# A change to a kernel

A Trainium2 kernel in raw Bass. Each change is traced through the code before it is run; then its result is given, and at the end why.

## The inputs

From the reference program:

~~~python
kernel_name = 'mk_recurrent_d1_jaxref_r8_78caa7'
~~~

The reference program's inputs, by name, type and shape:

~~~text
L0_attn_hidden_states: float32 [2, 1024, 512]
L0_attn_in_proj_w: float32 [10304, 512]
L0_attn_conv_weight: float32 [6144, 4]
L0_attn_conv_bias: float32 [6144]
L0_attn_dt_bias: float32 [64]
L0_attn_A_log: float32 [64]
L0_attn_D: float32 [64]
L0_attn_norm_weight: float32 [4096]
L0_attn_out_proj_w: float32 [512, 4096]
L0_ffn_lora_A: float32 [8, 16, 512]
L0_ffn_lora_B: float32 [8, 512, 16]
L0_ffn_W: float32 [512, 512]
L0_ffn_bias: float32 [512]
L0_ffn_lora_weights: float32 [8]
~~~

## The kernel

This version passes the check below. Parts that the changes do not touch are left out, as marked.

~~~python
from contextlib import ExitStack
import concourse.bass as bass
from concourse import mybir
F32 = mybir.dt.float32
F32R = mybir.dt.float32r
ALU = mybir.AluOpType
ACT = mybir.ActivationFunctionType
P = 128
BATCH, SEQ, DM = 2, 1024, 512
HEADS, HD, NS, GROUPS, TAPS = 64, 64, 128, 8, 4
INNER = HEADS * HD
GC = INNER // GROUPS
GH = HEADS // GROUPS
CONV = INNER + 2 * GROUPS * NS
KT = DM // P
XT = GC // P
MT = XT + 2
BLK = 512
NCH = SEQ // P
CPB = BLK // P
NBLK = SEQ // BLK
LORA_N, LORA_R = 8, 16
LORA_SCALE = 32 / 16
EPS = 1e-5
A_LOG_MAX = 88.7
EXP_ZERO = -200.0
NB = GROUPS * NBLK * BATCH
N = NB * CPB
TOK = BATCH * NCH
DRAIN = 2
CONV_AT, GATE_AT = 14, 20
STEPS = GATE_AT + CPB + 2
TURN = N // 2 - NCH + 1
class Waits:
    def __init__(self, engine):
        self.engine, self.passed = engine, {}
    def wait_ge(self, sem, n):
        if n > self.passed.get(sem.name, 0):
            self.passed[sem.name] = n
            self.engine.wait_ge(sem, n)
def batch(i):
    return i // (NCH * GROUPS)
def group(i):
    return i // NCH
def inner(i):
    return (NCH - 1) * (i // NCH) + min(i % NCH, NCH - 2) + 1
def later(i):
    return (NCH - 1) * (i // NCH) + i % NCH
def gated(i):
    return range(i + CPB - 1, min(i + CPB, N)) if i > 0 else ()
def linear_at(s):
    return s - 4 if 0 <= s - 4 < TOK else None
def decayed(i):
    return (NCH - 2) * (i // NCH) + min(i % NCH, NCH - 3) + 1
def tile_order(nb):
    return (1, 0, 3, 2, 5, 4) if nb == NB // 2 else tuple(range(MT))
def conv_no(nb, m):
    return nb * MT + tile_order(nb).index(m)
def conv_early(i):
    nb, r = i // CPB + 1, i % CPB
    return nb * MT + 2 * r - 1 if r and nb < NB else None
def conv_late(i):
    nb, r = i // CPB + 1, i % CPB
    return nb * MT + 2 * r if r < CPB - 1 and nb < NB else None
def taps_done(k):
    return (TAPS - 1) * (k + 1)
def tile_of(k):
    nb, at = divmod(k, MT)
    m = tile_order(nb)[at]
    g, blk = nb // NBLK % GROUPS, nb % NBLK
    return nb, m, blk, g * MT + m
def finished(i):
    u = i - DRAIN
    return u // (NCH * GROUPS) * NCH + u % NCH if u >= 0 and group(u) % GROUPS == GROUPS - 1 else None
def apart(f):
    return f >= NCH and f % 2 == 1
def landings(f):
    return sum(apart(k) == apart(f) for k in range(f + 1))
def heads_bc(ap, n=HD):
    return ap.unsqueeze(2).to_broadcast([P, GH, n])
def by_head(ap):
    return ap.rearrange("p (h c) -> p h c", h=GH)
def build(nc, hidden, w_in_t, conv_w, conv_b, dt_bias, a_log, d_skip, norm_w, w_out_t,
          lora_a, lora_b_t, w_ffn_t, ffn_bias, lora_w, out):
    ctx = ExitStack()
    with ctx:
        def sb(name, shape, dt=F32):
            return ctx.enter_context(nc.sbuf_tensor(name, shape, dt))
        def sem(name):
            return ctx.enter_context(nc.semaphore("s_" + name))
        decays_d = nc.dram_tensor("decays_d", [BATCH, NCH, HEADS, P], F32).ap()
        totals_d = nc.dram_tensor("totals_d", [BATCH, NCH, HEADS], F32).ap()
        prefix_d = nc.dram_tensor("prefix_d", [P, NCH, P], F32).ap()
        rows_d = nc.dram_tensor("rows_d", [BATCH, NCH, HEADS, P], F32).ap()
        ffn_d = nc.dram_tensor("ffn_d", [BATCH, NCH, P, DM], F32).ap()
        xn_d = nc.dram_tensor("xn_d", [2, NCH, P, KT, P], F32).ap()
# ... lines 97 to 113 left out
        xw = sb("xw", [P, GC])
        b_tok = sb("b_tok", [P, NS])
        last = sb("last", [P, GH, 1])
        square = sb("square", [P, GC])
        square_sum = sb("square_sum", [P, P])
        sgate = sb("sgate", [P, CPB, CPB, P])
        cpre = [sb(f"cpre{i}", [P, GH, P]) for i in range(2)]
# ... lines 121 to 127 left out
        eye8 = sb("eye8", [P, GH, P])
        ones = sb("ones", [P, 1])
        convw_sb = sb("convw_sb", [P, CONV // P, TAPS])
        convb_sb = sb("convb_sb", [P, CONV // P, 1])
# ... lines 132 to 144 left out
        def bank(name):
            return ctx.enter_context(nc.psum_tensor(name, [P, 512], F32))
        ps_conv = [bank(f"ps_conv{i}") for i in range(2)]
        turned_x, ps_g = bank("turned_x"), bank("ps_g")
        ps_gate, ps_out, ps_y, ps_s = bank("ps_gate"), bank("ps_out"), bank("ps_y"), bank("ps_s")
        turned = [turned_x, ps_g]
        S = {name: sem(name) for name in """
            lora_par par eye loraw lora_b stat mv var half rstd norm turn_x hi lo
            wffn landed_ffn landed_dt mm_ffn ffn_wl ffn_wh ffn_lo biased ffn_copy ffn_act landed_bias ffn_st0 ffn_st1 ffn_st2 ffn_st3
            nega mm_dt z absz e u negc lnu ru cru dt da dexp zero estart dstart pfx mm_pt pt
# ... lines 155 to 157 left out
            hi_out lo_out
            mm_conv tap0 tail edge_in edge_sum taps silu
            landed_decay0 landed_decay1 landed_decay2
            landed_rows0 landed_rows1 st_rows10 st_rows11 st_rows00 st_rows01
            mm_t dtx scan last xw mm_bt b_tok mm_g M skip cpre mm_gate sgate mm_in mm_u
            y state sdec square sum1 sum2 mm_ssq var2 rstd2 yg hi2 lo2 mm_out osum
            landed_io landed_io_apart st_xn0 st_xn1 st_xn2 st_xn3 landed_xn0 landed_xn1 fin1 fin2 last_out stored
            """.split()}
# ... lines 166 to 185 left out
        def in_cols(a, n):
            return w_in_t[:, a:a + n].rearrange("(t p) c -> p t c", p=P)
        def staged(at, cols):
            return stage[at][:, 0:KT * cols].rearrange("p (t c) -> p t c", t=KT)
        def token(t):
            return 1 - t // NCH, t % NCH
# ... lines 192 to 194 left out
        def gate_slot(k):
            return sgate[:, k % CPB, :, :] if k // CPB % 2 == 0 else sgate[:, :, k % CPB, :]
        def gate_bank(k):
            return ps_y if k < CPB and k % 2 == 0 else ps_gate
        def gate_of(m):
            return sgate[:, :, m % CPB, :] if m // CPB % 2 == 0 else sgate[:, m % CPB, :, :]
        def last_rooms(f):
            if apart(f):
                return stage[1][:, 0:DM], stage[1][:, DM:2 * DM], S["landed_io_apart"]
            return io[:, :], x_again[:, :], S["landed_io"]
        def turns(ps):
            return ps[:, :].rearrange("p (t c) -> p t c", t=KT)
        def chunk_cols(c):
            return slice(c * P, (c + 1) * P)
        def block_cols(c):
            return chunk_cols(c % CPB)
        RATES = [(1, 0), (1, 1), (0, 0), (0, 1)]
        def rate_rooms(q):
            b, j = RATES[q]
            if j == 0:
                return [decay[1][:, 0:BLK], decay[1][:, BLK:], decay[2][:, 0:BLK], decay[2][:, BLK:]]
            if b == 0:
                return [out_sum[:, c, :] for c in range(CPB, NCH)]
            return [io[:, :], x_again[:, :], prefix_dt[:, CPB:, :].rearrange("p c i -> p (c i)"), square[:, :]]
        def rate_part(s):
            return [(q, s - at) for q, at in ((0, 4), (1, 9), (2, 13), (3, 17)) if 0 <= s - at < 7]
        def part_of(q, n):
            rest = (3, 3, 6, 5)[q]
            return n if n < rest else n - 1 if rest < n < 7 else None
        block = ctx.enter_context(nc.Block())
        @block.sync
        def _(e):
            w = Waits(e)
            def norm_fetch(t):
                b, c = token(t)
                if t >= NCH:
                    w.wait_ge(S["turn_x"], t - NCH + 1)
                e.dma_start(out_sum[:, c, :], hidden[b, c * P:(c + 1) * P, :]).then_inc(landed_x[c], 16)
            def rate_store(q):
                b, j = RATES[q]
                es = rate_rooms(q)[1]
                w.wait_ge(S["estart"], q + 1)
                e.dma_start(decays_d[b, j * CPB:(j + 1) * CPB].rearrange("c h i -> h c i"),
                            es[0:HEADS, :].rearrange("h (c i) -> h c i", i=P)).then_inc(st_decays[b, j], 16)
# ... lines 239 to 256 left out
            def rate(q, part):
                if part == 4:
                    rate_store(q)
                if part == 5:
                    rate_totals(q)
            def fetch_conv_x(g):
                at = 0 if g == 0 else 1
                if g > 0:
                    w.wait_ge(S["hi_cbc"], KT * g)
                    w.wait_ge(S["lo_cbc"], KT * g)
                e.dma_start(staged(at, GC), in_cols(INNER + g % GROUPS * GC, GC)).then_inc(landed_stage[at], 16)
            def fetch_conv_bc(g):
                if g > 0:
                    w.wait_ge(S["hi_cx"], KT * (g + 1))
                    w.wait_ge(S["lo_cx"], KT * (g + 1))
                for i in range(2):
                    e.dma_start(staged(1, 2 * NS)[:, :, i * NS:(i + 1) * NS],
                                in_cols(2 * INNER + (i * GROUPS + g % GROUPS) * NS, NS)).then_inc(landed_stage[1], 16)
            def fetch_gate(g):
                if g == 0:
                    w.wait_ge(S["hi_cx"], KT)
                    w.wait_ge(S["lo_cx"], KT)
                else:
                    w.wait_ge(S["hi_out"], XT * g)
                    w.wait_ge(S["lo_out"], XT * g)
                e.dma_start(staged(0, GC), in_cols(g % GROUPS * GC, GC)).then_inc(landed_stage[0], 16)
            def fetch_out(g):
                w.wait_ge(S["hi_gate"], XT * (g + 1))
                w.wait_ge(S["lo_gate"], XT * (g + 1))
                e.dma_start(staged(0, DM), w_out_t[g % GROUPS * GC:(g % GROUPS + 1) * GC, :].rearrange(
                    "(t p) c -> p t c", p=P)).then_inc(landed_stage[0], 16)
            def fetch_decays(i):
                b, c = batch(i), i % NCH
                w.wait_ge(S["mm_in"], i - 2)
                if i in (1, 2):
                    w.wait_ge(S["mm_pt"], 3)
                    w.wait_ge(S["dstart"], 3)
                    w.wait_ge(st_rows[0, 0], 16)
                w.wait_ge(st_decays[b, c // CPB], 16)
                g = group(i) % GROUPS
                e.dma_start(decay[i % 3][:, :], decays_d[b, c, g * GH:(g + 1) * GH, :].rearrange(
                    "h i -> (h i)").partition_broadcast(P)).then_inc(landed_decay[i % 3], 16)
            def fetch_rows(i):
                b, c, k, g = batch(i), i % NCH, later(i) - 1, group(i) % GROUPS
                w.wait_ge(S["mm_in"], i - 1)
                w.wait_ge(st_rows[b, c // CPB], 16)
                e.dma_start(cpre[k % 2][:, :, :].rearrange("p h i -> p (h i)"),
                            rows_d[b, c, g * GH:(g + 1) * GH, :].rearrange("h i -> (h i)").partition_broadcast(P)
                            ).then_inc(landed_rows[k % 2], 16)
            def keep_normed(c):
                w.wait_ge(S["hi"], c + 1)
                w.wait_ge(S["lo"], c + 1)
                w.wait_ge(st_xn[c % CPB], 32 if c >= CPB else 0)
                for part, xn in enumerate((xn_hi, xn_lo)):
                    e.dma_start(xn_d[part, c], xn[:, :, chunk_cols(c)].bitcast(F32)).then_inc(st_xn[c % CPB], 16)
            def fetch_normed(c):
                w.wait_ge(S["mm_gate"], N // 2 - NCH + (c // CPB + 1) * CPB)
                w.wait_ge(S["mm_conv"], (NB // 2 - NBLK + 1 + c // CPB) * MT)
                w.wait_ge(st_xn[c % CPB], 64)
                for part, xn in enumerate((xn_hi, xn_lo)):
                    e.dma_start(xn[:, :, chunk_cols(c)].bitcast(F32), xn_d[part, c]).then_inc(landed_xn[c // CPB], 16)
            def reload_prefix(i):
                c = i - TURN
                w.wait_ge(S["dtx"], i)
                w.wait_ge(S["last"], inner(i - 1))
                w.wait_ge(S["sdec"], decayed(i - 2))
                w.wait_ge(st_prefix[c // CPB], 16)
                e.dma_start(prefix_dt[:, c, :], prefix_d[:, c, :]).then_inc(landed_prefix[c], 16)
                w.wait_ge(st_totals[1, c // CPB], 16)
                e.dma_start(total_bc[:, c * HEADS:(c + 1) * HEADS],
                            totals_d[1, c].partition_broadcast(P)).then_inc(landed_prefix[c], 16)
            def fetch_last(f):
# ... lines 329 to 341 left out
                for st in ffn_st:
                    w.wait_ge(st, 16 * TOK // CPB)
                factor, addend, landed = last_rooms(f)
                e.dma_start(factor, ffn_d[b, c]).then_inc(landed, 16)
                e.dma_start(addend, hidden[b, c * P:(c + 1) * P, :]).then_inc(landed, 16)
            def store(f):
                b, c = f // NCH, f % NCH
                w.wait_ge(S["fin2"], f + 1)
                w.wait_ge(S["osum"], N if f == TOK - 1 else 0)
                e.dma_start(out[b, c * P:(c + 1) * P, :], out_sum[:, c, :]).then_inc(S["stored"], 16)
            norm_fetch(0)
# ... lines 353 to 386 left out
            for i in range(N + DRAIN):
# ... lines 388 to 405 left out
                if i < N and left:
# ... lines 407 to 412 left out
                    if at == 6:
                        fetch_out(g + 1)
            store(TOK - 1)
            w.wait_ge(S["stored"], 16 * TOK)
            for b, j in RATES:
                w.wait_ge(st_decays[b, j], 16)
                w.wait_ge(st_totals[b, j], 16)
                w.wait_ge(st_rows[b, j], 16)
            for st in ffn_st:
                w.wait_ge(st, 16 * TOK // CPB)
            for j in range(NBLK):
                w.wait_ge(st_prefix[j], 16)
        @block.scalar
        def _(e):
            w = Waits(e)
            def split_hi(hi, raw, tiles, done):
                for t in tiles:
                    e.activation(hi[:, t, :], raw[:, t, :], ACT.Copy).then_inc(done, 1)
            def split_gate(g, tiles):
                w.wait_ge(landed_stage[0], 32 + 32 * g)
                for t in tiles:
                    w.wait_ge(S["mm_gate"], NCH * g - CPB + t + 1 if g > 0 else 0)
                    e.activation(wgate_hi[:, :, chunk_cols(t)], staged(0, GC)[:, :, chunk_cols(t)],
                                 ACT.Copy).then_inc(S["hi_gate"], 1)
            def split_conv_x(g, tiles):
                if g == 0:
                    w.wait_ge(landed_stage[0], 16)
                else:
                    w.wait_ge(landed_stage[1], 48 * g)
                    w.wait_ge(S["mm_conv"], (2 * g - 1) * MT + XT)
                split_hi(wconv_hi[:, :, 0:GC], staged(0 if g == 0 else 1, GC), tiles, S["hi_cx"])
            def split_conv_bc(g, tiles):
                w.wait_ge(landed_stage[1], 32 + 48 * g)
                if g > 0:
                    w.wait_ge(S["mm_conv"], 2 * g * MT)
                split_hi(wconv_hi[:, :, GC:], staged(1, 2 * NS), tiles, S["hi_cbc"])
            def conv(k):
                nb, m, blk, tile = tile_of(k)
                ps, acc = ps_conv[k % 2], xc[nb % 2][:, m, :]
                tap = convw_sb[:, tile, TAPS - 1:TAPS]
                w.wait_ge(S["mm_conv"], k + 1)
                if blk == 0:
                    w.wait_ge(S["edge_sum"], (TAPS - 1) * (nb // NBLK))
                    e.activation(tails[:, m, :], ps[:, BLK - TAPS + 1:], ACT.Copy).then_inc(S["tail"], 1)
                w.wait_ge(S["par"], 128)
                if nb == 0:
                    w.wait_ge(S["ffn_wh"], KT)
                    w.wait_ge(S["ffn_lo"], KT)
                elif nb == 1:
                    w.wait_ge(S["biased"], TOK)
                else:
                    w.wait_ge(S["mm_in"], CPB * (nb - 1))
                    w.wait_ge(S["skip"], CPB * (nb - 1))
                first = 0
                if blk:
                    first = TAPS - 1
                    w.wait_ge(S["edge_sum"], (TAPS - 1) * (nb // NBLK + 1))
                    for c in range(first):
                        e.activation(acc[:, c:c + 1], ps[:, c:c + 1], ACT.Identity, bias=edge[:, m, c:c + 1], scale=tap)
                e.activation(acc[:, first:], ps[:, first:], ACT.Identity, bias=convb_sb[:, tile, 0:1],
                             scale=tap).then_inc(S["tap0"], 1)
            def silu(k):
                nb, m, blk, tile = tile_of(k)
                w.wait_ge(S["taps"], taps_done(k))
                e.activation(xc[nb % 2][:, m, :], xc[nb % 2][:, m, :], ACT.Silu).then_inc(S["silu"], 1)
            def rate(q, part):
                b, j = RATES[q]
                zs, es, us, ds = rate_rooms(q)
                if part == 0:
# ... lines 482 to 485 left out
                    if q == 3:
                        w.wait_ge(S["turn_x"], TOK)
                    w.wait_ge(S["z"], q)
                    e.activation(zs, ps_out[:, :], ACT.Identity,
# ... lines 490 to 512 left out
            def norm_hi(t):
                b, c = token(t)
                ps = turned[t % 2]
                w.wait_ge(S["turn_x"], t + 1)
                if t >= NCH:
                    w.wait_ge(S["mm_dt"], 1 + c // CPB)
                    w.wait_ge(st_xn[c % CPB], 32 if c < CPB else 64)
                e.activation(xn_hi[:, :, chunk_cols(c)], turns(ps), ACT.Copy).then_inc(S["hi"], 1)
            e.dma_start(loraw_sb[:, :], lora_w).then_inc(S["lora_par"], 16)
            for dst, src in [(dtb_sb[0:HEADS, :], dt_bias), (dtb_sb[HEADS:P, :], dt_bias),
# ... lines 523 to 526 left out
            def gate_silu(k):
                w.wait_ge(S["mm_gate"], k + 1)
                w.wait_ge(S["yg"], k - CPB + 1 if k >= CPB else 0)
                if k < CPB:
                    w.wait_ge(ffn_st[k], 16 * TOK // CPB)
                e.activation(gate_slot(k), turns(gate_bank(k)), ACT.Silu).then_inc(S["sgate"], 1)
            for s in range(STEPS):
                if 1 <= s <= TOK:
                    norm_hi(s - 1)
                if s == 3:
# ... lines 537 to 561 left out
                for k in {0: (0, 1, 2), 1: (3,), 2: (4, 5)}.get(s - GATE_AT, ()):
                    silu(k)
                if 5 <= s < 5 + KT:
                    split_conv_x(0, [s - 5])
# ... lines 566 to 572 left out
            for i in range(N + DRAIN):
# ... lines 574 to 578 left out
                if 0 <= m < N and conv_late(m) is not None:
                    silu(conv_late(m))
                if i < N and at == 1:
                    w.wait_ge(S["scaled"], XT * (g + 1))
                    w.wait_ge(S["mm_ffn"], KT + TOK)
                    w.wait_ge(S["mm_out"], NCH * g)
                    split_hi(wout_hi, staged(0, DM), range(XT), S["hi_out"])
                if i < N and at < NCH - 1:
                    w.wait_ge(S["mm_bt"], inner(i))
                    w.wait_ge(S["mm_u"], inner(i) - 1)
                    e.activation(b_tok[:, :], ps_g[:, 0:P], ACT.Copy).then_inc(S["b_tok"], 1)
                if u >= 0:
                    w.wait_ge(S["mm_ssq"], u + 1)
                    w.wait_ge(S["rstd2"], u - 1)
                    w.wait_ge(S["half"], 2)
                    if i < N and at < NCH - 1:
                        w.wait_ge(S["mm_bt"], inner(i))
                    e.activation(mean_square[:, u % 2:u % 2 + 1], ps_g[:, 2 * P:2 * P + 1], ACT.Identity, bias=eps[:, :],
                                 scale=1.0 / GC).then_inc(S["var2"], 1)
                if 0 <= m < N:
                    w.wait_ge(S["y"], m + 1)
# ... lines 600 to 614 left out
                if i < N:
# ... lines 616 to 630 left out
                    if conv_early(i) is not None:
                        silu(conv_early(i))
                f = finished(i)
                if f is not None:
# ... lines 635 to 638 left out
        def _(e):
            w = Waits(e)
            def stats_of(t):
                b, c = token(t)
                w.wait_ge(landed_x[c], 16 * (t // NCH + 1))
                e.bn_stats(stats[:, c % 2, :], out_sum[:, c, :]).then_inc(S["stat"], 1)
                w.wait_ge(S["stat"], t + 1)
                w.wait_ge(S["norm"], t - NCH + 1)
                e.bn_aggr(mean_var[:, c, :], stats[:, c % 2, :]).then_inc(S["mv"], 1)
                w.wait_ge(S["mv"], t + 1)
                e.tensor_scalar(rstd[:, c:c + 1], mean_var[:, c, 1:2], EPS, None, ALU.add).then_inc(S["var"], 1)
            def norm_apply(t):
                b, c = token(t)
                buf = out_sum[:, c, :]
                w.wait_ge(S["rstd"], t + 1)
                e.tensor_scalar(buf, buf, mean_var[:, c, 0:1], rstd[:, c:c + 1], ALU.subtract,
                                ALU.mult).then_inc(S["norm"], 1)
            def norm_lo(t):
                b, c = token(t)
                cols = chunk_cols(c)
                ps = turned[t % 2]
                w.wait_ge(S["hi"], t + 1)
                if t >= NCH:
                    w.wait_ge(S["mm_dt"], 1 + c // CPB)
                    w.wait_ge(st_xn[c % CPB], 32 if c < CPB else 64)
                e.tensor_tensor(xn_lo[:, :, cols], turns(ps), xn_hi[:, :, cols].bitcast(F32),
                                ALU.subtract).then_inc(S["lo"], 1)
            def taps(k):
                nb, m, blk, tile = tile_of(k)
                ps, acc = ps_conv[k % 2], xc[nb % 2][:, m, :]
                w.wait_ge(S["tap0"], k + 1)
                for d in range(1, TAPS):
                    w.wait_ge(S["taps"], taps_done(k - 1) + d - 1 if d > 1 else 0)
                    e.scalar_tensor_tensor(acc[:, d:], ps[:, 0:BLK - d], convw_sb[:, tile, TAPS - 1 - d:TAPS - d],
                                           acc[:, d:], ALU.mult, ALU.add).then_inc(S["taps"], 1)
            def rate(q, part):
# ... lines 675 to 677 left out
                def starts(buf):
                    return buf.rearrange("p (c i) -> p c i", i=P)[heads, :, 0:1]
# ... lines 680 to 689 left out
                elif part == 3:
# ... lines 691 to 695 left out
                    w.wait_ge(S["dt"], 2 * q + 1)
                    e.scalar_tensor_tensor(ds, zs, 0.0, ds, ALU.max, ALU.add).then_inc(S["dt"], 1)
                    w.wait_ge(S["dt"], 2 * q + 2)
                    w.wait_ge(S["nega"], 3)
                    e.tensor_scalar(us, ds, nega_sb[:, 0:1], EXP_ZERO, ALU.mult, ALU.max).then_inc(S["da"], 1)
                elif part == 4:
                    e.memset(zs, 0.0).then_inc(S["zero"], 1)
# ... lines 703 to 711 left out
            for s in range(STEPS):
                if s < TOK:
                    stats_of(s)
                if 1 <= s <= TOK:
                    norm_apply(s - 1)
                if 2 <= s <= TOK + 1:
                    norm_lo(s - 2)
                if s == 1:
# ... lines 720 to 744 left out
            def fin(f, sums):
                acc = out_sum[:, f % NCH, :]
                factor, addend, _ = last_rooms(f)
                w.wait_ge(S["osum"], sums)
                w.wait_ge(S["ffn_act"], f + 1)
                e.tensor_tensor(acc, acc, factor, ALU.mult).then_inc(S["fin1"], 1)
                w.wait_ge(S["fin1"], f + 1)
                w.wait_ge(S["fin2"], f)
                e.tensor_tensor(acc, acc, addend, ALU.add).then_inc(S["fin2"], 1)
            for i in range(N + DRAIN):
# ... lines 755 to 758 left out
                if i < N:
# ... lines 760 to 774 left out
                                         ALU.mult, ALU.add).then_inc(S["scan"], 1)
                    if c < NCH - 1:
                        w.wait_ge(S["scan"], i + 1)
                        w.wait_ge(S["xw"], inner(i) - 1)
                        e.tensor_tensor(last[:, :, :], by_head(d[:, :])[:, :, P - 1:P], step_size.unsqueeze(2),
                                        ALU.mult).then_inc(S["last"], 1)
                        w.wait_ge(S["last"], inner(i))
                        w.wait_ge(S["biased"], TOK)
                        w.wait_ge(S["mm_u"], inner(i) - 1)
                        e.tensor_tensor(by_head(xw[:, :]), by_head(turned_x[:, :]),
                                        last[:, :, :].to_broadcast([P, GH, HD]), ALU.mult).then_inc(S["xw"], 1)
                if 0 <= m < N:
                    w.wait_ge(S["mm_in"], m + 1)
                    w.wait_ge(S["skip"], m + 1)
                    e.tensor_tensor(ps_y[:, :], ps_y[:, :], skip[:, :], ALU.add).then_inc(S["y"], 1)
                if 0 <= m < N and cm < NCH - 1:
                    new = state[(group(m) + cm) % 2]
                    w.wait_ge(S["mm_u"], inner(m))
                    w.wait_ge(S["sdec"], decayed(m - 1) if m > 0 else 0)
                    if cm > 0:
                        e.tensor_tensor(new[:, :], ps_s[:, :], new[:, :], ALU.add).then_inc(S["state"], 1)
                    else:
                        w.wait_ge(S["mm_in"], m - 1)
                        e.tensor_copy(new[:, :], ps_s[:, :]).then_inc(S["state"], 1)
                if 0 <= m < N:
                    w.wait_ge(S["square"], m + 1)
                    w.wait_ge(S["sgate"], m // CPB * CPB + CPB)
                    e.tensor_tensor(turns(ps_y), turns(ps_y), gate_of(m), ALU.mult).then_inc(S["yg"], 1)
                if u >= 0:
                    acc, scale = out_sum[:, u % NCH, :], rstd_col[:, u % 2:u % 2 + 1]
                    if u < N - 1:
                        w.wait_ge(S["mm_out"], u + 1)
                        w.wait_ge(S["rstd2"], u + 1)
                    if group(u) % GROUPS == 0:
                        if batch(u) > 0:
                            w.wait_ge(S["stored"], 16 * (u % NCH + 1))
                        e.tensor_scalar(acc, ps_out[:, :], scale, None, ALU.mult).then_inc(S["osum"], 1)
                    elif u == N - 1:
                        factor = last_rooms(TOK - 1)[0]
                        fin(TOK - 1, u - NCH + 1)
                        w.wait_ge(S["mm_out"], u + 1)
                        w.wait_ge(S["rstd2"], u + 1)
                        e.scalar_tensor_tensor(factor, ps_out[:, :], scale, factor, ALU.mult,
                                               ALU.mult).then_inc(S["last_out"], 1)
                        w.wait_ge(S["last_out"], 1)
                        w.wait_ge(S["fin2"], TOK)
                        e.tensor_tensor(acc, acc, factor, ALU.add).then_inc(S["osum"], 1)
                    else:
                        w.wait_ge(S["osum"], u - NCH + 1)
                        e.scalar_tensor_tensor(acc, ps_out[:, :], scale, acc, ALU.mult, ALU.add).then_inc(S["osum"], 1)
                if 0 <= m < N:
                    w.wait_ge(S["hi2"], m + 1)
                    w.wait_ge(S["mm_out"], m)
                    e.tensor_tensor(ynt_lo[:, :, :], turns(ps_y), ynt_hi[:, :, :].bitcast(F32),
                                    ALU.subtract).then_inc(S["lo2"], 1)
                if u == N - 2:
                    fin(TOK - 2, u + 1)
                if i < N and conv_early(i) is not None:
                    taps(conv_early(i))
                if i < N:
                    w.wait_ge(S["scan"], i + 1)
                    w.wait_ge(S["mm_g"], i + 1)
                    w.wait_ge(S["last"], inner(i))
                    e.tensor_tensor(by_head(d[:, :]), by_head(d[:, :]),
                                    ps_g[:, P:2 * P].unsqueeze(1).to_broadcast([P, GH, P]),
                                    ALU.mult).then_inc(S["M"], 1)
        @block.gpsimd
        def _(e):
            w = Waits(e)
            def split_lo(lo, raw, hi, tiles, done):
                for t in tiles:
                    e.tensor_tensor(lo[:, t, :], raw[:, t, :], hi[:, t, :].bitcast(F32), ALU.subtract).then_inc(done, 1)
            def split_gate(g, tiles):
                for t in tiles:
                    cols = chunk_cols(t)
                    w.wait_ge(S["hi_gate"], XT * g + t + 1)
                    e.tensor_tensor(wgate_lo[:, :, cols], staged(0, GC)[:, :, cols], wgate_hi[:, :, cols].bitcast(F32),
                                    ALU.subtract).then_inc(S["lo_gate"], 1)
            def split_conv_x(g, tiles):
                for t in tiles:
                    w.wait_ge(S["hi_cx"], KT * g + t + 1)
                    split_lo(wconv_lo[:, :, 0:GC], staged(0 if g == 0 else 1, GC), wconv_hi[:, :, 0:GC], [t], S["lo_cx"])
            def split_conv_bc(g, tiles):
                for t in tiles:
                    w.wait_ge(S["hi_cbc"], KT * g + t + 1)
                    split_lo(wconv_lo[:, :, GC:], staged(1, 2 * NS), wconv_hi[:, :, GC:], [t], S["lo_cbc"])
            def split_out(g, tiles):
                for t in tiles:
                    w.wait_ge(S["hi_out"], XT * g + t + 1)
                    split_lo(wout_lo, staged(0, DM), wout_hi, [t], S["lo_out"])
            def edges(g):
                tiles = slice(g % GROUPS * MT, (g % GROUPS + 1) * MT)
                w.wait_ge(S["tail"], MT * (g + 1))
                w.wait_ge(S["tap0"], MT * (2 * g + 1))
                w.wait_ge(S["par"], 128)
                for d in range(TAPS - 1, 0, -1):
                    w.wait_ge(S["edge_sum"], (TAPS - 1) * g + TAPS - 1 - d)
                    e.tensor_tensor(edge_in[:, :, 0:d], tails[:, :, TAPS - 1 - d:],
                                    convw_sb[:, tiles, TAPS - 1 - d:TAPS - d].to_broadcast([P, MT, d]),
                                    ALU.mult).then_inc(S["edge_in"], 1)
                    w.wait_ge(S["edge_in"], (TAPS - 1) * g + TAPS - d)
                    before = convb_sb[:, tiles, :].to_broadcast([P, MT, d]) if d == TAPS - 1 else edge[:, :, 0:d]
                    e.tensor_tensor(edge[:, :, 0:d], edge_in[:, :, 0:d], before,
                                    ALU.add).then_inc(S["edge_sum"], 1)
            def norm_rstd(t):
                c = token(t)[1]
                w.wait_ge(S["var"], t + 1)
                w.wait_ge(S["half"], 1)
                e.tensor_tensor(rstd[:, c:c + 1], rstd[:, c:c + 1], half[:, :], ALU.pow).then_inc(S["rstd"], 1)
            def fin_multiply(f):
                b, c = f // NCH, f % NCH
                acc = out_sum[:, c, :]
                factor, _, _ = last_rooms(f)
                w.wait_ge(S["osum"], (b * GROUPS + GROUPS - 1) * NCH + c + 1)
                w.wait_ge(S["ffn_act"], f + 1)
                e.tensor_tensor(acc, acc, factor, ALU.mult).then_inc(S["fin1"], 1)
            def fin_add(f):
                b, c = f // NCH, f % NCH
                acc = out_sum[:, c, :]
                w.wait_ge(S["fin1"], f + 1)
                e.tensor_tensor(acc, acc, last_rooms(f)[1], ALU.add).then_inc(S["fin2"], 1)
            e.memset(eye8[:, :, :], 0.0).then_inc(S["eye"], 1)
            w.wait_ge(S["eye"], 1)
            e.affine_select(out=eye8[:, :, :], in_=eye8[:, :, :], compare_op=ALU.not_equal, fill=1.0, base=0,
                            pattern=[[0, GH], [-1, P]], channel_multiplier=1).then_inc(S["eye"], 1)
            e.memset(ones[:, :], 1.0).then_inc(S["eye"], 1)
            e.memset(half[:, :], -0.5).then_inc(S["half"], 1)
            e.memset(eps[:, :], EPS).then_inc(S["half"], 1)
            for s in range(STEPS):
                if s < TOK:
                    norm_rstd(s)
                if s == 3:
# ... lines 907 to 927 left out
            for i in range(N + DRAIN):
                m, u = i - 1, i - DRAIN
                f = finished(i)
                if u >= 0:
                    col = slice(u % 2, u % 2 + 1)
                    w.wait_ge(S["var2"], u + 1)
                    w.wait_ge(S["osum"], u - 1)
                    e.tensor_tensor(rstd_col[:, col], mean_square[:, col], half[:, :], ALU.pow).then_inc(S["rstd2"], 1)
                if i < N:
                    g, at = divmod(i, NCH)
                    left = BATCH * GROUPS - 1 - g
                    if at == 1:
                        split_out(g, range(XT))
                    if at == 3 and left:
                        split_conv_x(g + 1, range(KT))
                    if at == 4 and left:
                        split_gate(g + 1, (0, 1))
                    if at == 5 and left:
                        split_conv_bc(g + 1, range(KT))
                    if at == 6 and left:
                        split_gate(g + 1, (2, 3))
                if i < N and i % NCH > 0:
                    k = later(i) - 1
                    w.wait_ge(landed_rows[k % 2], 16 * (k // 2 + 1))
                    w.wait_ge(S["silu"], conv_no(i // CPB, XT + 1) + 1)
                    e.tensor_tensor(cpre[k % 2][:, :, :], cpre[k % 2][:, :, :],
                                    xc[i // CPB % 2][:, XT + 1, block_cols(i % NCH)].unsqueeze(1).to_broadcast(
                                        [P, GH, P]), ALU.mult).then_inc(S["cpre"], 1)
                if 0 <= m < N:
                    bm, cm, gm = batch(m), m % NCH, group(m) % GROUPS
                    w.wait_ge(S["square"], m + 1)
                    e.tensor_tensor(square[:, 0:2 * P], square[:, 0:2 * P], square[:, 2 * P:], ALU.add).then_inc(S["sum1"], 1)
                    w.wait_ge(S["sum1"], m + 1)
                    w.wait_ge(S["mm_ssq"], m)
                    e.tensor_tensor(square_sum[:, :], square[:, 0:P], square[:, P:2 * P], ALU.add).then_inc(S["sum2"], 1)
                    if cm < NCH - 2:
                        new, dec = state[(group(m) + cm) % 2], state[(group(m) + cm + 1) % 2]
                        w.wait_ge(S["state"], inner(m))
                        if bm == 0:
                            w.wait_ge(S["pt"], 3 + (cm + 1) // CPB)
                            w.wait_ge(landed_totals[(cm + 1) // CPB], 16)
                        else:
                            w.wait_ge(landed_prefix[cm + 1], 32)
                        w.wait_ge(S["mm_in"], m + 1 if cm > 0 else m)
                        w.wait_ge(S["sdec"], decayed(m - 1) if m > 0 else 0)
                        first = (cm + 1) * HEADS + gm * GH
                        e.tensor_tensor(by_head(dec[:, :]), by_head(new[:, :]), heads_bc(total_bc[:, first:first + GH]),
                                        ALU.mult).then_inc(S["sdec"], 1)
                if i < N:
                    nb, gi = i // CPB, group(i) % GROUPS
                    w.wait_ge(S["silu"], max(conv_no(nb, t) for t in range(XT)) + 1)
                    w.wait_ge(S["par"], 128)
                    w.wait_ge(S["y"], i)
                    w.wait_ge(S["biased"], TOK)
                    e.tensor_tensor(turns(skip), xc[nb % 2][:, 0:XT, block_cols(i % NCH)],
                                    dskip_sb[:, gi * XT:(gi + 1) * XT].unsqueeze(2).to_broadcast([P, XT, P]),
                                    ALU.mult).then_inc(S["skip"], 1)
                if i < N and i % NCH == 0:
                    edges(group(i))
                if f is not None and f < TOK - 2:
                    fin_multiply(f)
                    fin_add(f)
        @block.tensor
        def _(e):
            w = Waits(e)
            def passes(ps, a, b, n, second, third, done):
                (a_hi, a_lo), (b_hi_, b_lo_) = a, b
                for t in range(n):
                    e.matmul(ps, a_hi(t), b_hi_(t), start=t == 0, stop=False)
                second()
                for t in range(n):
                    e.matmul(ps, a_lo(t), b_hi_(t), start=False, stop=False)
                third()
                for t in range(n - 1):
                    e.matmul(ps, a_hi(t), b_lo_(t), start=False, stop=False)
                e.matmul(ps, a_hi(n - 1), b_lo_(n - 1), start=False, stop=True).then_inc(done, 1)
            def xn_cols(cols):
                return lambda t: xn_hi[:, t, cols], lambda t: xn_lo[:, t, cols]
            def weights(hi, lo, cols):
                return lambda t: hi[:, t, cols], lambda t: lo[:, t, cols]
            def turn_x(t):
                b, c = token(t)
                src, ps = out_sum[:, c, :], turned[t % 2]
                w.wait_ge(S["norm"], t + 1)
                w.wait_ge(S["eye"], 2)
                w.wait_ge(S["lo"], t - 1)
                for k in range(KT - 1):
                    e.transpose(ps[:, k * P:(k + 1) * P], src[:, k * P:(k + 1) * P], eye)
                e.transpose(ps[:, (KT - 1) * P:], src[:, (KT - 1) * P:], eye).then_inc(S["turn_x"], 1)
            def conv(k):
                nb, m, blk, tile = tile_of(k)
                g = nb // NBLK
                ready = NCH + (blk + 1) * CPB
                if m < XT:
                    w.wait_ge(S["hi_cx"], KT * (g + 1))
                else:
                    w.wait_ge(S["hi_cbc"], KT * (g + 1))
                w.wait_ge(S["hi"], ready)
                if nb >= NB // 2:
                    w.wait_ge(landed_xn[blk], 32 * CPB)
                def w_lo_ready():
                    w.wait_ge(S["lo_cx"] if m < XT else S["lo_cbc"], KT * (g + 1))
                def xn_lo_ready():
                    w.wait_ge(S["lo"], ready)
                w.wait_ge(S["taps"], taps_done(k - 2))
                passes(ps_conv[k % 2][:, :], weights(wconv_hi, wconv_lo, chunk_cols(m)),
                       xn_cols(slice(blk * BLK, (blk + 1) * BLK)), KT, w_lo_ready, xn_lo_ready, S["mm_conv"])
            def rate(q, part):
                b, j = RATES[q]
                if part == 0:
                    ready = (0 if b == 1 else NCH) + (j + 1) * CPB
                    w.wait_ge(S["hi_dt"], KT)
                    w.wait_ge(S["hi"], ready)
                    w.wait_ge(S["z"], q)
                    passes(ps_out[:, :], (lambda t: dt_hi[:, t, :], lambda t: dt_lo[:, t, :]),
                           xn_cols(slice(j * BLK, (j + 1) * BLK)), KT,
                           lambda: w.wait_ge(S["lo_dt"], KT), lambda: w.wait_ge(S["lo"], ready), S["mm_dt"])
                elif part == 5:
                    ds = rate_rooms(q)[3]
                    w.wait_ge(S["pfx"], q + 1)
                    w.wait_ge(S["pt"], q)
                    for i in range(CPB - 1):
                        e.transpose(ps_s[:, i * P:(i + 1) * P], ds[:, i * P:(i + 1) * P], eye)
                    e.transpose(ps_s[:, (CPB - 1) * P:], ds[:, (CPB - 1) * P:], eye).then_inc(S["mm_pt"], 1)
            def gate(k):
                t, blk, group_no = k % XT, k // XT % NBLK, k // NCH
                w.wait_ge(S["ffn_copy"], TOK if k > 0 else TOK - 1)
                w.wait_ge(S["sgate"], k if k > CPB else k - 1)
                w.wait_ge(S["hi_gate"], XT * group_no + t + 1)
                w.wait_ge(S["hi"], TOK if k >= XT else NCH + CPB)
                w.wait_ge(S["lo"], TOK if k >= XT else NCH + CPB)
                if k >= N // 2:
                    w.wait_ge(landed_xn[blk], 32 * CPB)
                passes(gate_bank(k)[:, :], weights(wgate_hi, wgate_lo, chunk_cols(t)),
                       xn_cols(slice(blk * BLK, (blk + 1) * BLK)), KT,
                       lambda: w.wait_ge(S["lo_gate"], XT * group_no + t + 1), lambda: None, S["mm_gate"])
            def turn_xc(i):
                nb = i // CPB
                w.wait_ge(S["lo"], TOK - 1)
                w.wait_ge(S["dtx"], i)
                w.wait_ge(S["xw"], inner(i - 1) if i > 0 else 0)
                for t in range(XT):
                    w.wait_ge(S["silu"], conv_no(nb, t) + 1)
                    tr = e.transpose(turned_x[:, t * P:(t + 1) * P], xc[nb % 2][:, t, block_cols(i % NCH)], eye)
                tr.then_inc(S["mm_t"], 1)
            for s in range(STEPS):
                if 1 <= s <= TOK:
                    turn_x(s - 1)
                if s == 2:
                    w.wait_ge(S["lora_b"], 1)
                    w.wait_ge(S["wffn"], 32)
                    for t in range(KT):
                        w.wait_ge(S["ffn_wl"], t - 1)
                        e.matmul(ps_conv[t % 2][:, :], lora_a_sb[:, t * P:(t + 1) * P], lora_bs_sb, start=True,
                                 stop=True).then_inc(S["mm_ffn"], 1)
                for q, n in rate_part(s):
                    if part_of(q, n) in (0, 5) and s < GATE_AT:
                        rate(q, part_of(q, n))
                if CONV_AT <= s < CONV_AT + MT:
                    w.wait_ge(S["ffn_wl"], KT)
                    conv(s - CONV_AT)
                t = linear_at(s)
                if t is not None:
                    b, c = token(t)
                    w.wait_ge(S["hi"], t + 1)
                    w.wait_ge(S["ffn_wh"], KT)
                    w.wait_ge(S["ffn_copy"], t - 1)
                    passes((ps_y if t % 2 == 0 else ps_gate)[:, :], xn_cols(chunk_cols(c)),
                           weights(wout_hi, wout_lo, slice(0, DM)), KT,
                           lambda: w.wait_ge(S["lo"], t + 1), lambda: w.wait_ge(S["ffn_lo"], KT), S["mm_ffn"])
                if GATE_AT <= s < GATE_AT + CPB:
                    gate(s - GATE_AT)
                if s == GATE_AT + 2:
                    turn_xc(0)
                if s == GATE_AT + CPB - 1:
                    rate(3, 5)
            def sum_squares(u):
                w.wait_ge(S["eye"], 3)
                w.wait_ge(S["sum2"], u + 1)
                w.wait_ge(S["M"], min(u + DRAIN, N))
                e.matmul(ps_g[:, 2 * P:2 * P + 1], square_sum[:, :], ones[:, :], start=True, stop=True,
                         skip_group_check=True).then_inc(S["mm_ssq"], 1)
            def yn_lo_ready(u):
                if u == N - 1:
                    sum_squares(u)
                w.wait_ge(S["lo2"], u + 1)
            for i in range(N + DRAIN):
                m, u = i - 1, i - DRAIN
                xb, cc = xc[i // CPB % 2], block_cols(i % NCH)
                cm, gm = m % NCH, group(m)
                if u >= 0:
                    gu = group(u)
                    w.wait_ge(S["z"], len(RATES))
                    w.wait_ge(S["osum"], u)
                    w.wait_ge(S["hi2"], u + 1)
                    w.wait_ge(S["hi_out"], XT * (gu + 1))
                    passes(ps_out[:, :], (lambda t: ynt_hi[:, t, :], lambda t: ynt_lo[:, t, :]),
                           weights(wout_hi, wout_lo, slice(0, DM)), XT, lambda: yn_lo_ready(u),
                           lambda: w.wait_ge(S["lo_out"], XT * (gu + 1)), S["mm_out"])
                if 0 <= m < N:
                    mx, dx = decay[m % 3], dtx[m % 2]
                    w.wait_ge(S["M"], m + 1)
                    w.wait_ge(S["sgate"], CPB - 1)
                    w.wait_ge(S["dtx"], m + 1)
                    w.wait_ge(S["lo2"], m)
                    if cm > 0:
                        w.wait_ge(S["state"], inner(m - 1))
                        w.wait_ge(S["cpre"], later(m))
                        before, c_left = state[(gm + cm - 1) % 2], cpre[(later(m) - 1) % 2]
                    for two in range(0, GH, 2):
                        for h in (two, two + 1):
                            y_h = ps_y[h % 2 * HD:(h % 2 + 1) * HD, h // 2 * P:(h // 2 + 1) * P]
                            mixed = e.matmul(y_h, dx[:, h * HD:(h + 1) * HD], mx[:, h * P:(h + 1) * P], start=True,
                                             stop=cm == 0, skip_group_check=True)
                        if cm > 0:
                            for h in (two, two + 1):
                                y_h = ps_y[h % 2 * HD:(h % 2 + 1) * HD, h // 2 * P:(h // 2 + 1) * P]
                                mixed = e.matmul(y_h, before[:, h * HD:(h + 1) * HD], c_left[:, h, :], start=False,
                                                 stop=True, skip_group_check=True)
                    mixed.then_inc(S["mm_in"], 1)
                if 0 <= u < N - 1:
                    sum_squares(u)
                if i < N and i % NCH < NCH - 1:
                    w.wait_ge(S["silu"], conv_no(i // CPB, XT) + 1)
                    w.wait_ge(S["M"], i)
                    w.wait_ge(S["var2"], u if u >= 0 else 0)
                    w.wait_ge(S["lo"], TOK)
                    e.transpose(ps_g[:, 0:P], xb[:, XT, cc], eye).then_inc(S["mm_bt"], 1)
                if i < N and conv_early(i) is not None:
                    conv(conv_early(i))
                for k in gated(i):
                    gate(k)
                late_first = i < N and conv_early(i) is None and conv_late(i) is not None
                if late_first:
                    conv(conv_late(i))
                if i < N and i % NCH < NCH - 1:
                    w.wait_ge(S["pt"], 3 if i < 3 else 4)
                    w.wait_ge(S["b_tok"], inner(i))
                    w.wait_ge(S["xw"], inner(i))
                    w.wait_ge(S["state"], inner(m) if m >= 0 else 0)
                    e.matmul(ps_s[:, :], b_tok[:, :], xw[:, :], start=True, stop=True).then_inc(S["mm_u"], 1)
                if i < N and conv_late(i) is not None and not late_first:
                    conv(conv_late(i))
                if i + 1 < N:
                    turn_xc(i + 1)
                if i < N:
                    w.wait_ge(S["silu"], conv_no(i // CPB, XT + 1) + 1)
                    w.wait_ge(S["var2"], u + 1 if u >= 0 else 0)
                    if i % NCH < NCH - 1:
                        w.wait_ge(S["b_tok"], inner(i))
                    e.matmul(ps_g[:, P:2 * P], xb[:, XT, cc], xb[:, XT + 1, cc], start=True, stop=True,
                             skip_group_check=True).then_inc(S["mm_g"], 1)
def kernel(L0_attn_hidden_states, L0_attn_in_proj_w, L0_attn_conv_weight, L0_attn_conv_bias, L0_attn_dt_bias,
           L0_attn_A_log, L0_attn_D, L0_attn_norm_weight, L0_attn_out_proj_w, L0_ffn_lora_A, L0_ffn_lora_B,
           L0_ffn_W, L0_ffn_bias, L0_ffn_lora_weights):
    import numpy as np
    import concourse.bacc as bacc
    from concourse.bass_utils import run_bass_kernel_spmd
    lay = np.ascontiguousarray
    def by_group(a):
        x, bc = a[:INNER // P].reshape(GROUPS, XT, P, -1), a[INNER // P:].reshape(2, GROUPS, P, -1).swapaxes(0, 1)
        return lay(np.concatenate([x, bc], axis=1).transpose(2, 0, 1, 3).reshape(P, CONV // P, -1))
    arrays = {
        "hidden": lay(L0_attn_hidden_states),
        "w_in_t": lay(np.asarray(L0_attn_in_proj_w).T),
        "conv_w": by_group(np.asarray(L0_attn_conv_weight).reshape(CONV // P, P, TAPS)),
        "conv_b": by_group(np.asarray(L0_attn_conv_bias).reshape(CONV // P, P, 1)),
        "dt_bias": lay(L0_attn_dt_bias).reshape(HEADS, 1),
        "a_log": lay(L0_attn_A_log).reshape(HEADS, 1),
        "d_skip": lay(np.repeat(np.asarray(L0_attn_D), HD).reshape(INNER // P, P).T),
        "norm_w": lay(np.asarray(L0_attn_norm_weight).reshape(INNER // P, P).T),
        "w_out_t": lay(np.asarray(L0_attn_out_proj_w).T),
        "lora_a": lay(L0_ffn_lora_A).reshape(LORA_N * LORA_R, DM),
        "lora_b_t": lay(np.asarray(L0_ffn_lora_B).transpose(0, 2, 1)).reshape(LORA_N * LORA_R, DM),
        "w_ffn_t": lay(np.asarray(L0_ffn_W).T),
        "ffn_bias": lay(L0_ffn_bias),
        "lora_w": lay(np.repeat(np.asarray(L0_ffn_lora_weights), LORA_R)).reshape(LORA_N * LORA_R, 1),
    }
    nc = bacc.Bacc("TRN2", target_bir_lowering=False, num_devices=1)
    args = [nc.dram_tensor(name, a.shape, mybir.dt.from_np(a.dtype), kind="ExternalInput").ap()
            for name, a in arrays.items()]
    out = nc.dram_tensor("out", (BATCH, SEQ, DM), F32, kind="ExternalOutput").ap()
    build(nc, *args, out)
    r = run_bass_kernel_spmd(nc, [arrays], core_ids=[0])
    return r.results[0]["out"]
~~~

## The check

Each version is built for the chip and then run in the instruction-level simulator with its race detector on. The run must end, and the outputs must be finite and agree with the reference within bounds. A version can fail by a data race, a semaphore race, a deadlock, NaN or inf, wrong values, a read of memory that it has not written, or a refusal by the build. The simulator fills memory that was never written with NaN and refuses most reads of bytes that still belong to an earlier tile.

## Change 1, to the kernel above

~~~diff
--- before.py
+++ after.py
@@ -834,6 +834,9 @@
                 if i < N:
                     w.wait_ge(S["scan"], i + 1)
                     w.wait_ge(S["mm_g"], i + 1)
+                    w.wait_ge(S["var2"], u + 1 if u >= 0 else 0)
+                    if i % NCH < NCH - 1:
+                        w.wait_ge(S["b_tok"], inner(i))
                     w.wait_ge(S["last"], inner(i))
                     e.tensor_tensor(by_head(d[:, :]), by_head(d[:, :]),
                                     ps_g[:, P:2 * P].unsqueeze(1).to_broadcast([P, GH, P]),
@@ -990,6 +993,9 @@
         @block.tensor
         def _(e):
             w = Waits(e)
+            def halves(ps, a, b):
+                e.matmul(ps[0:HD, :], a[:, 0:HD], b, start=True, stop=True, skip_group_check=True)
+                return e.matmul(ps[HD:, :], a[:, HD:], b, start=True, stop=True, skip_group_check=True)
             def passes(ps, a, b, n, second, third, done):
                 (a_hi, a_lo), (b_hi_, b_lo_) = a, b
                 for t in range(n):
@@ -1105,8 +1111,7 @@
                 w.wait_ge(S["eye"], 3)
                 w.wait_ge(S["sum2"], u + 1)
                 w.wait_ge(S["M"], min(u + DRAIN, N))
-                e.matmul(ps_g[:, 2 * P:2 * P + 1], square_sum[:, :], ones[:, :], start=True, stop=True,
-                         skip_group_check=True).then_inc(S["mm_ssq"], 1)
+                halves(ps_g[:, 2 * P:2 * P + 1], square_sum[:, :], ones[:, :]).then_inc(S["mm_ssq"], 1)
             def yn_lo_ready(u):
                 if u == N - 1:
                     sum_squares(u)
@@ -1145,6 +1150,13 @@
                                 mixed = e.matmul(y_h, before[:, h * HD:(h + 1) * HD], c_left[:, h, :], start=False,
                                                  stop=True, skip_group_check=True)
                     mixed.then_inc(S["mm_in"], 1)
+                if i < N:
+                    w.wait_ge(S["silu"], conv_no(i // CPB, XT + 1) + 1)
+                    w.wait_ge(S["var2"], u if u >= 0 else 0)
+                    w.wait_ge(S["b_tok"], inner(m) if m >= 0 else 0)
+                    w.wait_ge(S["M"], i)
+                    w.wait_ge(S["lo"], TOK)
+                    halves(ps_g[:, P:2 * P], xb[:, XT, cc], xb[:, XT + 1, cc]).then_inc(S["mm_g"], 1)
                 if 0 <= u < N - 1:
                     sum_squares(u)
                 if i < N and i % NCH < NCH - 1:
@@ -1170,13 +1182,6 @@
                     conv(conv_late(i))
                 if i + 1 < N:
                     turn_xc(i + 1)
-                if i < N:
-                    w.wait_ge(S["silu"], conv_no(i // CPB, XT + 1) + 1)
-                    w.wait_ge(S["var2"], u + 1 if u >= 0 else 0)
-                    if i % NCH < NCH - 1:
-                        w.wait_ge(S["b_tok"], inner(i))
-                    e.matmul(ps_g[:, P:2 * P], xb[:, XT, cc], xb[:, XT + 1, cc], start=True, stop=True,
-                             skip_group_check=True).then_inc(S["mm_g"], 1)
 def kernel(L0_attn_hidden_states, L0_attn_in_proj_w, L0_attn_conv_weight, L0_attn_conv_bias, L0_attn_dt_bias,
            L0_attn_A_log, L0_attn_D, L0_attn_norm_weight, L0_attn_out_proj_w, L0_ffn_lora_A, L0_ffn_lora_B,
            L0_ffn_W, L0_ffn_bias, L0_ffn_lora_weights):
~~~

### Trace

1. The hunks in order.
 - VectorE, M(i): adds waits on `var2` (u + 1) and `b_tok` (`inner(i)`) before the read of `ps_g[:, P:2P]`.
 - TensorE: adds `halves`, two matmuls on output partitions 0:64 and 64:128.
 - `sum_squares`: one matmul becomes `halves` on `ps_g[:, 2P:2P+1]`, with `mm_ssq` on the second.
 - TensorE loop: the `mm_g` product, now by `halves`, sits after `mm_in` and before `sum_squares(u)`. It waits on `silu`, `var2` >= u, `b_tok` >= `inner(m)`, `M` >= i and `lo` >= TOK.
 - TensorE loop end: the old `mm_g` block goes, with its waits `silu`, `var2` >= u + 1 and `b_tok` >= `inner(i)`.

2. Is `halves` legal and equal in value? A matmul computes `lhsT.T @ rhs`, so `a[:, 0:HD]` gives output rows 0..63 and `a[:, HD:]` gives rows 64..127. Contraction is over 128 partitions in both. Outputs start at partitions 0 and 64, both allowed column tile positions. The kernel already writes fp32 products to `ps_y[h % 2 * HD:(h % 2 + 1) * HD, ...]` with M = 64. Widths are 128 and 1 column, inside one bank. The value is unchanged.

3. Do the two `start=True` flags hurt anything? The Trainium skill's PSUM page says the flag clears has_written bits, not data, over the bank in the quadrants written. The first covers quadrants 0 and 1, the second 2 and 3. Every write into `ps_g` in the main loop (transpose, G, sum of squares) is a single complete product, with no open accumulation. Clearing bits loses nothing.

4. Does one increment on the second half cover the first? The tensor engine page of the Trainium skill states that matmuls start and complete in program order, and different column tiles may share a bank. So `mm_g` and `mm_ssq` on the last half cover both.

5. The new order on TensorE in iteration i for bank `ps_g` is G(i), then ssq(u) with u = i - 2, then bt(i). Readers are VectorE M(i) of G, ScalarE `b_tok` of bt, ScalarE `var2` of ssq. Any overlap of two engines in this bank is a collision, so each pair needs an edge.

6. Can G(i) overwrite or collide with a reader of iteration i - 1? M(i-1) is closed by `w.wait_ge(S["M"], i)`. The reader `var2(u-1)` is the u-th increment, closed by `var2` >= u. The `b_tok` reader is closed by `inner(m)`. With i = 8: m = 7, `inner(7)` = 0 + min(7, 6) + 1 = 7, all seven transposes of group 0. With i = 9: `inner(8)` = 7 + 0 + 1 = 8. The counts match. The prologue's norm readers are closed by `lo` >= TOK, and each `lo` waits on its `hi`.

7. Can M(i) read while ssq(u) or bt(i) is written behind G(i)? This is what the added VectorE waits are for. i = 0: u < 0, `b_tok` >= 1, whose ScalarE copy waits `mm_bt` >= 1, so bt(0) has landed. i = 5: `var2` >= 4 means ssq(3) was written and read; `b_tok` >= 6 does the same for bt(5). i = 7: no bt; `var2` >= 6 covers ssq(5), and `inner(7)` is not needed. The last, i = N - 1 = 127 within group 15 (N = 32 * 4 = 128): `var2` >= 126 covers ssq(125). ScalarE reads are also finished by then, so VectorE and ScalarE do not meet.

8. Can a ScalarE read meet a TensorE write? `b_tok(i)` waits `mm_bt` >= `inner(i)`, which completes after G(i) and ssq(u). `var2(u)` waits the same `mm_bt` when at < NCH - 1, and at at = 7 waits `mm_ssq` >= u + 1, the last write. The next write into the bank is G(i+1), held by M >= i + 1, itself behind both reads. At i = 128 there is no G: ssq(126) waits M >= 128, and M(127) waited `var2` >= 126, so the reader of ssq(125) is done. At i = 129, ssq(127) comes after `osum` >= 127; that accumulation waited `rstd2` >= 127, which waits `var2` >= 127. Closed.

9. Is there a cycle? M(i) needs `b_tok(i)`, which needs bt(i), which needs M >= i, from the previous trip. M(i) needs `var2(u)`, which needs ssq(u), which needs M >= min(u + 2, N) = i and `sum2` >= u + 1, made by GpSimd in trip i - 1. VectorE already waited `rstd2` >= u + 1 for `osum` in the same trip, so `var2` adds no new dependency. For `b_tok`, ScalarE waits `mm_u` >= `inner(i)` - 1, made in trip i - 1 or earlier. No edge returns to M(i).

10. Does the earlier `silu` wait of G(i) stall? At i = 4: `conv_no(1, 5)` + 1 = 12. Conv 11 is `conv_early(3)` = 6 + 6 - 1, computed on TensorE in trip 3, its taps on VectorE in trip 3 before M(3), its silu on ScalarE in trip 3. None lies in trip 4. In the swapped order at nb = 16, tile 5 has index 4, a `conv_late` of r = 2, whose silu comes in ScalarE's r = 3 trip. At i = 0 the six silus run in the prologue. ScalarE lines between are partly left out; the printed ones there serve trip i's earlier products. No cycle is visible.

11. Did anything lean on `mm_g` or `M` coming after `turn_xc(i+1)`, `mm_u(i)` or the convs? `xw` overwrites are behind `mm_u`, `ps_s` reads behind `mm_u`, taps behind `tap0`, `y` behind `mm_in`. The `turned_x` reader's own opening waits (lines 760 to 774) are left out; `mm_t` exists as a semaphore for that data, but its wait is not visible. That remains a small doubt.

12. Are the operands of G(i) still intact? xc block nb - 2 is overwritten only after `mm_in` >= CPB * (nb - 1). Each `mm_in` follows M, G and bt of its trip. `xb` and `cc` are set at the loop top, before the new use.

13. Weighed: no fault is found. The riskiest new access is M(i) reading `ps_g[:, P:2P]` with ssq(u) and bt(i) now issued after G(i) into the same bank. It is closed by the added `w.wait_ge(S["b_tok"], inner(i))` and `w.wait_ge(S["var2"], u + 1 ...)`. The forecast is a pass, with the left-out `mm_t` wait as the residual risk.

Verdict before the run: it passes the check (chance of passing: 88 in 100).

### Result

The version failed with a data race.

~~~text
RaceCondition: Single-core race (core 0)
READ(xc0) without proper synchronization with prior op WRITE(xc0) which is Activation instruction #964, but this READ is only synchronized with Activation instructions through #962.
Prior Instruction I-2811 : ACT Activation wait:S[s_taps]>=306 out=[dt.float32@xc0_set+2048:[[3072, 128], [1, 512]]] in=[dt.float32@xc0_set+2048:[[3072, 128], [1, 512]], 0, 1, 0] func=ActivationFunctionType.Silu  update:S[s_silu]++1
Current Instruction I-17929 :  PE Matmult wait:S[s_var2]>=62 out=[dt.float32@ps_g_set+128:[[512, 64], [1, 128]]] in=[dt.float32@xc0_set+2560:[[3072, 128], [1, 128]], dt.float32@xc0_set+2048:[[3072, 128], [1, 64]]] start_tensor_calc=True stop_tensor_calc=True tile_size=(128, 64) tile_position=(0, 0) 
~~~

## Trying a fix

The message's PE Matmult is the first half of G(64): `s_var2` >= 62 is its `u`, and it reads `xc0` at 2560 (tile 5) and 2048 (tile 4). The prior op is the Silu on tile 4, after `s_taps` >= 306 = 3 * 102, so conv 101. At i = 64, nb = 16 and `tile_order` is (1, 0, 3, 2, 5, 4): `conv_no(16, XT + 1)` is 100 and `conv_no(16, XT)` is 101. The moved block's `silu` wait therefore asks for 101 increments, and tile 4 needs 102. Before the change, `mm_bt`'s wait for 102 stood ahead of G(64); moving the product above the transpose lost it. This repair covers both operands at the product itself. The later waits then pass without further work. The `cpre` wait reads tile 5 alone, and `turn_xc` and `skip` cover their tiles.

~~~diff
--- before.py
+++ after.py
@@ -1152,5 +1152,5 @@
                     mixed.then_inc(S["mm_in"], 1)
                 if i < N:
-                    w.wait_ge(S["silu"], conv_no(i // CPB, XT + 1) + 1)
+                    w.wait_ge(S["silu"], max(conv_no(i // CPB, t) for t in (XT, XT + 1)) + 1)
                     w.wait_ge(S["var2"], u if u >= 0 else 0)
                     w.wait_ge(S["b_tok"], inner(m) if m >= 0 else 0)
~~~

The wait at i = 64 becomes 102, so both tiles are written before G(64). Other blocks keep their count, since tile 5 is last there. No cycle is expected: conv 101 is `conv_early(63)`, with its product, taps and Silu all in trip 63, as in every ordinary block. The remaining risk is a second fault after trip 64, in the reloads or the two tail trips; the printed waits there close, so a pass is likely. Chance of passing: 93 in 100.

The patched version passed the check.

The pass confirms that covering both tiles closes the race and that no second fault stood behind it in the check; the patched version was not run on a chip. It is a real cure and orders no more than the operands need. Only block 16 waits for one more Silu, which the transpose behind it awaits anyway. The moved product and the halves stay.

## Why change 1 failed

A product needs a wait that covers the producer of each operand it reads, and one count stands for two tiles only where it reaches at least the later of the two. The rule comes from the code and the message. Before the change the transpose's own `silu` wait, earlier on the TensorE queue, protected the product. `M` >= 64 does not replace it: `taps(conv_early(63))` precedes M(63), but the Silu itself does not. The Trainium skill's architecture page calls unsynchronised access by two engines a real hazard, so a chip could multiply tile 4 before its Silu (not run).

The trace in hindsight. Step 10 fell short. It wrote "In the swapped order at nb = 16, tile 5 has index 4" and then tested only whether the wait could stall, not whether the count also covered tile 4, the other operand. Step 12 asked "Are the operands of G(i) still intact?" but looked only at later overwrites, not at the Silu that produces them. Step 1 listed the removed block's waits, yet no step noted the wait that the old product inherited from the transpose. `tile_order`, `conv_no` and the operand list `xb[:, XT, cc], xb[:, XT + 1, cc]` are all printed and give the gap by arithmetic. Step 13's "no fault is found" falls with these. The `ps_g` counts of steps 6 to 8 recount correctly, and the patched version passed with them unchanged. The doubt in step 11 about `mm_t` was not the cause.

To carry over. When an instruction moves ahead of a neighbour on its queue, list every operand and check that the waits at or before its new place on the queue cover each producer, including those the neighbour's wait had covered. Where one count stands for several tiles, evaluate it at every exception in the order function.
